# A change to a kernel

A Trainium2 kernel in raw Bass. Each change is traced through the code before it is run; then its result is given, and at the end why.

## The inputs

From the reference program:

~~~python
kernel_name = 'mk_hybrid_d2_jaxref_r8_3f3c28'
~~~

The reference program's inputs, by name, type and shape:

~~~text
L0_attn_a_x: float32 [4, 1024, 128]
L0_attn_a_W_in: float32 [128, 128]
L0_attn_a_b_in: float32 [128]
L0_attn_a_log_A: float32 [16, 8]
L0_attn_a_B_p: float32 [16, 8]
L0_attn_a_C_p: float32 [16, 8]
L0_attn_a_W_out: float32 [128, 128]
L0_attn_a_b_out: float32 [128]
L0_attn_a_gamma: float32 [128]
L0_attn_a_beta: float32 [128]
L0_attn_b_Wq: float32 [128, 128]
L0_attn_b_bq: float32 [128]
L0_attn_b_Wk: float32 [128, 128]
L0_attn_b_bk: float32 [128]
L0_attn_b_Wv: float32 [128, 128]
L0_attn_b_bv: float32 [128]
L0_ffn_gate: float32 [128, 8]
L0_ffn_experts_w1: float32 [8, 128, 512]
L0_ffn_experts_w2: float32 [8, 512, 128]
L0_ffn_experts_w3: float32 [8, 128, 512]
L1_attn_a_Wq: float32 [128, 128]
L1_attn_a_bq: float32 [128]
L1_attn_a_Wk: float32 [128, 128]
L1_attn_a_bk: float32 [128]
L1_attn_a_Wv: float32 [128, 128]
L1_attn_a_bv: float32 [128]
L1_attn_a_Wp: float32 [128, 128]
L1_attn_a_bp: float32 [128]
L1_attn_a_rel_bias_table: float32 [32, 16]
L1_attn_b_w_qkv: float32 [128, 3072]
L1_attn_b_w_out: float32 [1024, 128]
L1_attn_b_ln_g: float32 [128]
L1_attn_b_ln_b: float32 [128]
L1_attn_b_mem_beta: float32 [1, 16, 1, 1]
L1_ffn_w_router: float32 [128, 4]
L1_ffn_w_v: float32 [4, 128, 1024]
L1_ffn_w_proj: float32 [4, 512, 128]
~~~

## The kernel

This version passes the check below. Parts that the changes do not touch are left out, as marked.

~~~python
from contextlib import ExitStack
import concourse.bass as bass
from concourse import mybir
F32 = mybir.dt.float32
U32 = mybir.dt.uint32
I32 = mybir.dt.int32
ALU = mybir.AluOpType
ACT = mybir.ActivationFunctionType
AX_X = mybir.AxisListType.X
P = 128
BATCH, SEQ = 4, 1024
NT = BATCH * SEQ // P
CT = 4
CHUNK = CT * P
# ... lines 15 to 19 left out
    def sb(self, name, shape, dt=F32):
        return self.ctx.enter_context(self.nc.sbuf_tensor(f"{self.prefix}_{name}", shape, dt))
    def ps(self, name, shape, dt=F32):
# ... lines 23 to 45 left out
def bl(ap, n):
    return ap.unsqueeze(2).to_broadcast([ap.shape[0], ap.shape[1], n])
# ... lines 48 to 73 left out
        last = nc.vector.bn_stats(raw[:, k, :], tile_of(g.X, c * CT + k))
    ch.link(last)
    for k in range(CT):
        last = nc.vector.bn_aggr(g.mv4[:, k, :], raw[:, k, :])
    ch.link(last)
    return nc.vector.tensor_copy(g.MV[:, bass.ds(c * CT, CT), :], g.mv4[:])
def ssm_layer(nc, g, x, w_in_t, b_in, log_a, b_p, c_p, w_out_t, b_out, gamma, beta):
    with ExitStack() as ctx:
# ... lines 82 to 101 left out
        made, params_turned, params_ready, e_ready, setup = (s.sem(n) for n in ("made", "params_turned", "params_ready", "e_ready", "setup"))
# ... lines 103 to 110 left out
        with nc.Block() as block:
# ... lines 112 to 123 left out
            def _(pool):
                nc.gpsimd.memset(g.ident[:], 0.0).then_inc(made, 1)
# ... lines 126 to 142 left out
            def _(act):
# ... lines 144 to 163 left out
                def copy_turned(c):
# ... lines 165 to 167 left out
                    nc.scalar.activation(xt[:, c % 2, :], ps_t[c % 2][:], ACT.Copy).then_inc(xt_ready, 1)
# ... lines 169 to 211 left out
            def _(pe):
# ... lines 213 to 229 left out
                def output(c):
                    pe.wait_ge(y_ready, c + 1)
                    for k in range(CT):
                        last = nc.tensor.matmul(ps_o[c % 2][:, k, :], y[:, c % 2, k * P:k * P + P], woc[:], start=False, stop=True,
                                                skip_group_check=True)
# ... lines 235 to 237 left out
                nc.tensor.transpose(ps_o[1][:, 0, 0:4], params[:], g.ident[0:4, 0:4]).then_inc(params_turned, 1)
# ... lines 239 to 256 left out
            def _(dve):
# ... lines 258 to 272 left out
                def constants():
# ... lines 274 to 281 left out
                    nc.vector.tensor_copy(decay[:], cols[:, 4:5].to_broadcast([P, CHUNK])).then_inc(setup, 1)
                    dve.wait_ge(setup, 5)
                def scan(c):
# ... lines 285 to 289 left out
                    first = 0.0 if c % 2 == 0 else y[:, 0, CHUNK - 1:CHUNK]
                    nc.vector.tensor_tensor_scan(y[:, c % 2, :], decay[:], bh[:, c % 2, :], first, ALU.mult, ALU.add).then_inc(y_ready, 1)
# ... lines 292 to 351 left out
def expert_layer(nc, g, name, experts, top, weights, gate_w, up_of, down, result=None):
# ... lines 353 to 356 left out
    SLOTS = K + E - 1
# ... lines 358 to 362 left out
    with ExitStack() as ctx:
# ... lines 364 to 371 left out
        first = s.sb("first", [P, NT])
# ... lines 373 to 379 left out
        tiles, done, start = s.sb("tiles", [P, E]), s.sb("done", [P, E]), s.sb("start", [P, E])
# ... lines 381 to 388 left out
        sums, codes = s.sb("sums", [P, top, SLOTS]), s.sb("codes", [P, top, SLOTS])
        held, past_mid, tok, second, spare = (s.sb(n, [P, SLOTS]) for n in ("held", "past_mid", "tok", "second", "spare"))
# ... lines 391 to 401 left out
        ps = s.ps("ps", [P, 8, 512])
# ... lines 403 to 409 left out
        S = {n: s.sem(n) for n in names}
# ... lines 411 to 422 left out
        with nc.Block() as block:
            @block.sync
            def _(sp):
# ... lines 426 to 435 left out
                if result is not None:
                    for c in range(NC_):
                        if pool_adds(c):
                            sp.wait_ge(S["x_ready"], c + 1 if top == 2 else c // 2 + 1)
# ... lines 440 to 444 left out
            def _(pool):
# ... lines 446 to 469 left out
                pool.sem_inc(S["made"], 1)
# ... lines 471 to 488 left out
                for c in range(NC_):
                    if pool_adds(c):
# ... lines 491 to 500 left out
                        nc.gpsimd.tensor_tensor(xc, xc, got[:, top - 1, c * CT:c * CT + CT, :], ALU.add).then_inc(S["x_ready"], 1)
            @block.scalar
            def _(act):
# ... lines 504 to 506 left out
                nc.scalar.activation(gate_wide[:, 0:E], gate_w[:], ACT.Copy).then_inc(S["gate_ready"], 1)
                def logits_copied(b):
                    act.wait_ge(S["lg_ready"], 4 * b + 4)
                    nc.scalar.activation(turned_lg[:, b, :], ps[:, 4 + b, :], ACT.Copy).then_inc(S["lg_copied"], 1)
                for c in range(NC_):
# ... lines 512 to 514 left out
                    nc.scalar.activation(xt[:, c % 4, :], ps[:, c % 4, :], ACT.Copy).then_inc(S["xt_ready"], 1)
# ... lines 516 to 519 left out
                nc.scalar.activation(later_bf[:], later[:], ACT.Copy).then_inc(S["later_ready"], 1)
# ... lines 521 to 528 left out
                def turned_rows(n):
                    act.wait_ge(S["x_turned"], n + 1)
                    nc.scalar.activation(xst[:, n % 2, :], ps[:, 4, 0:P], ACT.Copy).then_inc(S["xst_ready"], 1)
# ... lines 532 to 536 left out
                def up_weights(n):
                    e = nc.values_load(table_e[0:1, n:n + 1], engines=(mybir.EngineType.Activation,), min_val=0, max_val=E - 1,
                                       skip_runtime_bounds_check_because="table_e counts the experts that end before a slot and is cut at E - 1 by VectorE")
                    if n >= WS:
                        act.wait_ge(S["u_ready"], n - WS + 1)
                    nc.scalar.activation(up_w[:, n % WS, :], up_of(e), ACT.Copy).then_inc(S["up_copied"], 1)
# ... lines 543 to 560 left out
            def _(pe):
# ... lines 562 to 604 left out
                def turn_rows(n):
# ... lines 606 to 608 left out
                    nc.tensor.transpose(ps[:, 4, 0:P], xs[:, n % XS, :], g.ident[:]).then_inc(S["x_turned"], 1)
# ... lines 610 to 627 left out
                for n in range(SLOTS):
# ... lines 629 to 635 left out
                    up(n, CHUNK, 2 + n % 2).then_inc(S["u_ready"], 1)
# ... lines 637 to 644 left out
            def _(dve):
# ... lines 646 to 712 left out
                nc.vector.tensor_copy(token_at[:], tok[:]).then_inc(S["table_ready"], 1)
# ... lines 714 to 717 left out
                nc.vector.tensor_tensor(result_at[:], tok[:], spare[:], ALU.add).then_inc(S["place_ready"], 1)
# ... lines 719 to 723 left out
                def hidden(n):
                    dve.wait_ge(S["silu_ready"], n + 1)
                    dve.wait_ge(S["u_ready"], n + 1)
# ... lines 727 to 750 left out
                def measure(c):
                    if pool_adds(c):
                        dve.wait_ge(S["x_ready"], c + 1 if top == 2 else c // 2 + 1)
# ... lines 754 to 768 left out
def landmark_layer(nc, g, wq, bq, wk, bk, wv, bv):
# ... lines 770 to 775 left out
    with ExitStack() as ctx:
# ... lines 777 to 783 left out
        nmx, sums, rs = s.sb("nmx", [P, NT, 2]), s.sb("sums", [P, NT, 2]), s.sb("rs", [P, NT, 2])
# ... lines 785 to 792 left out
        loaded, made, spread = (s.sem(n) for n in ("loaded", "made", "spread"))
# ... lines 794 to 802 left out
        with nc.Block() as block:
# ... lines 804 to 834 left out
            def _(act):
                nc.scalar.activation(std[:], g.MV[:, :, 1], ACT.Sqrt, bias=g.eps[:, 0:1]).then_inc(std_ready, 1)
                def copy_xt(c):
                    act.wait_ge(turned, c + 1)
                    nc.scalar.activation(xt[:, c // 2 % 2, c % 2, :], ps_o[:].rearrange("p a b -> p (a b)"), ACT.Copy).then_inc(xt_ready, 1)
# ... lines 840 to 846 left out
                def copy_eqt(k):
# ... lines 848 to 851 left out
                    nc.scalar.activation(eqt[:, b % 2, h * CT:h * CT + CT, :], ps_t[:], ACT.Copy).then_inc(eqt_ready, 1)
# ... lines 853 to 864 left out
            def _(pe):
# ... lines 866 to 879 left out
                def sum_tile(n):
# ... lines 881 to 892 left out
                    nc.tensor.transpose(ps_t[:, n % CT, :], eq[:, n % 4, :], g.ident[:]).then_inc(summed, 1)
# ... lines 894 to 915 left out
                nc.tensor.matmul(ps_sum[:, 1, 0:3 * P], g.ones[0:1, :], brow[:].rearrange("p a b -> p (a b)"), start=True, stop=True).then_inc(spread, 1)
# ... lines 917 to 943 left out
            def _(dve):
# ... lines 945 to 947 left out
                for c in range(AHEAD):
# ... lines 949 to 952 left out
                    if c == 0:
                        dve.wait_ge(spread, 1)
                        nc.vector.tensor_copy(bias[:], ps_sum[:, 1, 0:3 * P]).then_inc(spread, 1)
                dve.wait_ge(spread, 2)
# ... lines 957 to 1017 left out
def causal_layer(nc, g, wq, bq, wk, bk, wv, bv, wp, bp, table, wq_sw, bq_sw, wk_sw, bk_sw, rope, onehot):
    H, D = 16, 8
# ... lines 1020 to 1135 left out
    with ExitStack() as ctx:
# ... lines 1137 to 1157 left out
        pt = s.sb("pt", [P, 8, CHUNK])
        ysb, yrs = s.sb("ysb", [P, 2, CHUNK]), s.sb("yrs", [P, TB, G4])
        yy = s.sb("yy", [P, TB, P])
        oT = s.sb("oT", [P, SEQ])[:]
# ... lines 1162 to 1167 left out
        ps = s.ps("ps", [P, 8, 512])
# ... lines 1169 to 1187 left out
        st_ready, bias_added, p_ready, pv_done = (s.sem(n) for n in ("st_ready", "bias_added", "p_ready", "pv_done"))
# ... lines 1189 to 1200 left out
        with nc.Block() as block:
            @block.sync
            def _(sp):
# ... lines 1204 to 1223 left out
                def stack(u):
# ... lines 1225 to 1229 left out
                    heads = slice(gr * G4, gr * G4 + G4)
                    q_rows = dram_pieces[0][b % 2].rearrange("a d h t -> (a d) h t")[:, heads]
                    k_rows = dram_pieces[1][b % 2].rearrange("d c h t -> (d c) h t")[:, heads]
                    sp.dma_start(stacks[0:KD, u % 3, 0], q_rows.unsqueeze(1).to_broadcast([NP * D, NP, G4, SEQ])).then_inc(stacks_loaded[u % 3], 16)
                    for a in range(NP):
                        sp.dma_start(stacks[a * NP * D:(a + 1) * NP * D, u % 3, 1], k_rows).then_inc(stacks_loaded[u % 3], 16)
# ... lines 1236 to 1244 left out
                sp.dma_start(dram_toeplitz, bass.AP(dram_bias.tensor, P - 1, [[384, H], [-1, P], [1, W2]])).then_inc(toeplitz_stored, 16)
# ... lines 1246 to 1248 left out
            def _(pool):
# ... lines 1250 to 1257 left out
                nc.gpsimd.memset(vp[:, :, :, :, D:D + 1], 1.0).then_inc(filled, 1)
# ... lines 1259 to 1292 left out
            def _(act):
                nc.scalar.activation(norm_std[:], g.MV[:, :, 1], ACT.Sqrt, bias=g.eps[:, 0:1]).then_inc(std_ready, 1)
                def turn_bias(gr, n):
                    heads = slice(gr * G4 // 2, gr * G4 // 2 + G4 // 2)
                    turned = slot_row(n).rearrange("p (h r w) -> p r h w", r=2, w=W2)
                    act.wait_ge(slot_filled, n + 1)
                    nc.scalar.activation(bias_kp[:, 0, heads], turned[:, 0], ACT.Copy).then_inc(bias_copied, 1)
                    nc.scalar.activation(bias_kd[:, heads], turned[:, 1], ACT.Copy).then_inc(bias_copied, 1)
                    act.wait_ge(bias_rest1, gr + 1)
                    nc.scalar.activation(bias_kp[:, 1, heads], bias_rest[:, gr], ACT.Copy).then_inc(bias2, 1)
                def turn_x(b, n):
                    act.wait_ge(slot_filled, n + 1)
                    nc.scalar.activation(xt[:], slot_row(n), ACT.Copy).then_inc(xt_ready, 1)
                    act.wait_ge(xt_ready, b + 1)
                    act.sem_inc(slot_free[n % 2], 1)
                def split(b, side, part):
# ... lines 1309 to 1312 left out
                    for h, cols in enumerate(halves_of(b)):
                        if part == 0:
                            act.wait_ge(full_ready, projected(b, side, (h + 1) * len(parts_of(b)) // len(halves_of(b)) - 1))
                            nc.scalar.activation(piece[:, 0, cols], full[:, cols], ACT.Copy).then_inc(piece1, 1)
                        if part == 2:
                            act.wait_ge(rest1, pieces_made(b, side, h))
                            nc.scalar.activation(piece[:, 1, cols], full[:, cols], ACT.Copy).then_inc(piece2, 1)
                def values(b, n):
                    act.wait_ge(slot_filled, n + 1)
                    nc.scalar.activation(vp[:, b % 2, :, :, 0:D], slot(n).rearrange("p a (t h d) -> p (a t) h d", t=CT, d=D), ACT.Copy).then_inc(vp_ready, 1)
                    act.wait_ge(vp_ready, b + 1)
                    act.sem_inc(slot_free[n % 2], 1)
                def scores(u, bi, j0):
                    lo, mid, hi = span(*blocks[bi])
                    c0 = blocks[bi][0] * CHUNK
                    for j in range(j0, j0 + 2):
# ... lines 1329 to 1337 left out
                        nc.scalar.activation(pt[:, i % 8, lo - c0:hi - c0], ps[:, tile_bank(i), lo - c0:hi - c0], ACT.Exp, scale=SCALE).then_inc(p_ready, 1)
                def copy_y(u, bi):
# ... lines 1340 to 1343 left out
                    nc.scalar.activation(ysb[:, k % 2, :], ps[:, 7, :], ACT.Copy).then_inc(y_copied, 1)
                def turn_y(b, n):
                    act.wait_ge(slot_filled, n + 1)
                    nc.scalar.activation(oT, slot_row(n), ACT.Copy).then_inc(oT_ready, 1)
# ... lines 1348 to 1351 left out
            def _(pe):
# ... lines 1353 to 1356 left out
                nc.tensor.transpose(ps[:, S0, 0:5], brows[:], g.ident[0:5, 0:5]).then_inc(brows_turned, 1)
                pe.wait_ge(table_loaded, 16 * 2)
                pe.wait_ge(filled, 2)
                nc.tensor.matmul(ps[0:H, 0, 0:384], table_sb[:, :], pick_sb, start=True, stop=True).then_inc(slot_filled, 1)
# ... lines 1361 to 1405 left out
                def lower(u, n):
                    pe.wait_ge(m_ready, u + 1)
                    claim(n)
                    nc.tensor.transpose(slot_row(n)[0:ROWS, 0:P], m_all[:], g.ident[:]).then_inc(slot_filled, 1)
                def scores(u, bi, j0):
# ... lines 1411 to 1419 left out
                    for j in range(j0, j0 + 2):
                        i = u * NS + bi * G4 + j
                        if i >= NSB:
                            pe.wait_ge(p_ready, i - NSB + 1)
# ... lines 1424 to 1430 left out
                def products(u, bi):
# ... lines 1432 to 1440 left out
                    for j in range(G4):
                        i = u * NS + bi * G4 + j
                        pe.wait_ge(p_ready, i + 1)
                        nc.tensor.matmul(ps[32 * j:32 * j + D + 1, 7, lo - c0:hi - c0], vp[:, b % 2, kt, gr * G4 + j, :], pt[:, i % 8, lo - c0:hi - c0],
                                         start=(kt == 0), stop=(kt == 4 * q4 + 3), skip_group_check=True).then_inc(pv_done, 1)
# ... lines 1446 to 1457 left out
                def out(b, n):
                    pe.wait_ge(oT_ready, b + 1)
                    claim(n)
                    for h in range(2):
                        for k in range(CT):
                            last = nc.tensor.matmul(slot(n)[:, h, k * P:k * P + P], oT[:, h * CHUNK + k * P:h * CHUNK + k * P + P], w[:, 5, :],
# ... lines 1464 to 1468 left out
            def _(dve):
                ch = Chain(dve, chain)
                nc.vector.tensor_copy(ident_bf[:], g.ident[:]).then_inc(ident_ready, 1)
# ... lines 1472 to 1474 left out
                def turn_x(b, n):
                    if b == 0:
# ... lines 1477 to 1480 left out
                        nc.vector.tensor_copy(bias_rows, ps[0:H, 0, 0:384]).then_inc(bias_made, 1)
# ... lines 1482 to 1486 left out
                        nc.vector.tensor_copy(bv_wide[:], bv_col.to_broadcast([P, P])).then_inc(bv_spread, 1)
# ... lines 1488 to 1521 left out
                def turn_bias(gr, n):
                    heads = slice(gr * G4 // 2, gr * G4 // 2 + G4 // 2)
                    turned = slot_row(n).rearrange("p (h r w) -> p r h w", r=2, w=W2)
                    dve.wait_ge(bias_copied, 2 * gr + 2)
                    nc.vector.tensor_tensor(bias_rest[:, gr], turned[:, 0], bias_kp[:, 0, heads], ALU.subtract).then_inc(bias_rest1, 1)
# ... lines 1527 to 1529 left out
                    nc.vector.tensor_tensor(bias_kp[:, 2, heads], bias_rest[:, gr], bias_kp[:, 1, heads], ALU.subtract).then_inc(bias_split, 1)
# ... lines 1531 to 1571 left out
                def gather_y(u, n):
# ... lines 1573 to 1577 left out
                    ch.link(nc.vector.reciprocal(yrs[:], turned[:, :, :, D]))
                    nc.vector.tensor_tensor(yy[:, :, gr * G4 * D:gr * G4 * D + G4 * D].rearrange("p t (j d) -> p t j d", d=D),
                                            turned[:, :, :, 0:D], yrs[:].unsqueeze(3).to_broadcast([P, TB, G4, D]), ALU.mult).then_inc(yy_ready, 1)
                    dve.wait_ge(yy_ready, u + 1)
                    dve.sem_inc(slot_free[n % 2], 1)
                def out(b, n):
# ... lines 1584 to 1589 left out
                    if b == BATCH - 1:
# ... lines 1591 to 1600 left out
def memory_layer(nc, g, wq, wk, wv, w_out, ln_g, ln_b, mem_beta, rope):
    H, D, SEG = 16, 64, 32
    W = SEQ // SEG
    QH = 4
    NQ = H // QH
    PB = QH // 2
# ... lines 1607 to 1613 stand in the diff
    with ExitStack() as ctx:
        s = Scope(nc, ctx, "im")
        norm = Norm(nc, g, s)
        w2 = s.sb("w2", [P, 2, H // 2, P])
        wv_s = s.sb("wv", [P, H * D])
        wo = s.sb("wo", [P, H // 2, P])
        lncol = s.sb("lncol", [P, 2])
        cs = s.sb("cs", [P, 2, SEG])
        mask = s.sb("mask", [P, PB, SEG])
        gate = s.sb("gate", [P, 3, H])
        xn = s.sb("xn2", [P, 2, CT, P])
        XT = s.sb("xt_all", [P, W, BATCH * SEG])
        ee, rr, below = s.sb("ee", [P, 4 * P]), s.sb("rr", [P, 4 * P]), s.sb("below", [P, 4 * P])
        t1, t2, mates = s.sb("t1", [P, 4 * P]), s.sb("t2", [P, 2, 4 * P]), s.sb("mates", [P, 2, 4 * P])
        rope_qk = s.sb("rope_qk", [P, 2, 2 * PB, P])
        el = s.sb("el", [P, 3, 2 * PB, P])
        mem = s.sb("mem", [P, NQ, BATCH, PB, E1])
        lift = s.sb("lift", [P, NQ, 2, QH * D])
        uu = s.sb("uu", [P, 2, QH, E1])
# ... lines 1633 to 1640 stand in the diff
        raw = s.sb("raw", [P, BATCH, 6])
# ... lines 1642 to 1652 stand in the diff
        def both_banks(first, width):
            return ps[:, 0:2, first:first + width]
        def pairs(ap):
            return ap.rearrange("p (e k) d -> p e k d", e=2)
        def over(ap, n):
            return ap.rearrange("p (e k) -> p e k", e=2).unsqueeze(3).to_broadcast([P, 2, PB, n])
        def sorted_heads(ap):
            return ap.rearrange("p (k e) d -> p e k d", e=2)
        prev_view, num_view = (both_banks(c, PB * E1).rearrange("p e (k d) -> p e k d", k=PB) for c in (PR, NU))
        score_view = both_banks(SC, PB * SEG)
        def values_of(j):
            return lift[:, j % NQ, 0].rearrange("p (h d) -> p h d", h=QH)
        parts = [(i, PB * q) for i in range(W // 4) for q in range(NQ)]
        products, added_in, stats_in = {}, {}, {}
        for p, (i, first) in enumerate(parts):
            for b in range(BATCH):
                slot = GROUP * (i + 1) + 4 + (2 * first + b) // (1 if i < W // 4 - 2 else 2)
                if i == W // 4 - 1:
                    slot = N + 1 + first // PB
                products.setdefault(slot, []).append((p, b))
            added_in[slot + 1] = p
            if p % NQ == NQ - 1 and i < W // 4 - 1:
                for b in range(BATCH):
                    stats_in[slot + 2 + b] = (i, b)
        adds_by = [sum(at <= k for at in added_in) for k in range(N + 7)]
        def idle(*_):
            pass
        with nc.Block() as block:
            @block.sync
            def _(sp):
# ... lines 1683 to 1690 left out
                for k in range(N):
# ... lines 1692 to 1697 left out
            def _(pool):
                nc.gpsimd.memset(mask[:], 0.0).then_inc(S["made"], 1)
                for b in range(BATCH):
                    pool.wait_ge(S["made"], b + 1)
                    nc.gpsimd.affine_select(out=mask[32 * b:32 * b + 32], in_=mask[32 * b:32 * b + 32], compare_op=ALU.is_ge, fill=-1.0e30,
                                            base=0, pattern=[[0, PB], [-1, SEG]], channel_multiplier=1).then_inc(S["made"], 1)
                pool.wait_ge(S["made"], 5)
                nc.gpsimd.memset(mem[:], 0.0).then_inc(S["made"], 1)
                pool.wait_ge(S["made"], 6)
                nc.gpsimd.memset(mem[:, :, :, :, D:E1], -1.0e-6).then_inc(S["made"], 1)
# ... lines 1708 to 1732 stand in the diff
                    pool.wait_ge(S["ab_used"], k + 1)
                    pool.wait_ge(mates_ready[k % 2], 32 * (k // 2 + 1))
                    nc.gpsimd.tensor_tensor(rope_qk[:, k % 2].rearrange("p a b -> p (a b)"), t1[:], mates[:, k % 2, :], ALU.subtract).then_inc(S["rope_ready"], 1)
                def features(k):
                    pool.wait_ge(S["below_exp"], k + 1)
                    if k >= 3:
                        pool.wait_ge(S["recalled"], k - 2)
                    nc.gpsimd.tensor_tensor(el[:, k % 3].rearrange("p a b -> p (a b)"), ee[:], rr[:], ALU.add).then_inc(S["el_ready"], 1)
                for k in range(N + 3):
# ... lines 1742 to 1748 stand in the diff
            def _(act):
                norm.act_std(act)
                act.wait_ge(S["rows_loaded"], 32)
                for c in range(2 * BATCH):
                    b, h = c // 2, c % 2
                    act.wait_ge(S["turned"], c + 1)
                    nc.scalar.activation(XT[:, h * 16:h * 16 + 16, b * SEG:b * SEG + SEG], ps[:, 2 + c % 2, :].rearrange("p (w t) -> p w t", t=SEG), ACT.Identity,
                                         scale=lncol[:, 0:1], bias=lncol[:, 1:2]).then_inc(S["xt_ready"], 1)
                act.wait_ge(S["gate_loaded"], 16)
                nc.scalar.activation(gate[:, 1, :], gate[:, 0, :], ACT.Exp, scale=-1.0)
                nc.scalar.activation(gate[:, 2, :], gate[:, 0, :], ACT.Exp).then_inc(S["g_ready"], 1)
                def copy_out(j):
                    act.wait_ge(S["weighed"], j + 1)
# ... lines 1762 to 1768 stand in the diff
                        act.wait_ge(S["el_ready"], k)
                    nc.scalar.activation(below[:], b_qk, ACT.Relu, scale=-1.0).then_inc(S["below_ready"], 1)
                    nc.scalar.activation(rr[:], b_qk, ACT.Relu).then_inc(S["er_ready"], 1)
                    act.wait_ge(S["below_ready"], k + 1)
                    nc.scalar.activation(ee[:], below[:], ACT.Exp, scale=-1.0).then_inc(S["below_exp"], 1)
                def recall(j):
                    act.wait_ge(S["nm_ready"], j + 1)
                    if j:
                        act.wait_ge(S["pn_ready"], j)
                    for h in range(QH):
                        last = nc.scalar.activation(pe_[:, h, :], s1[:, h, :], ACT.Exp, bias=nm[:, h:h + 1], accum_out=sm[:, j % 2, h:h + 1])
                    last.then_inc(S["p_ready"], 1)
                def lift_out(k):
                    act.wait_ge(S["lift_ready"], k + 1)
                    if k >= NQ:
                        act.wait_ge(S["weighed"], k - NQ + 1)
                    nc.scalar.activation(lift[:, k % NQ].rearrange("p a b -> p (a b)"), b_lift, ACT.Copy).then_inc(S["lifted"], 1)
                for k in range(-1, N + 5):
                    if 0 <= k - 4 < N:
                        copy_out(k - 4)
                    if 0 <= k < N:
                        lift_out(k)
                    if k + 1 < N:
                        features(k + 1)
                    if 0 <= k - 2 < N:
                        recall(k - 2)
            @block.tensor
            def _(pe):
                def for_heads(fn):
                    for blk in range(PB):
                        for b in range(BATCH):
                            for parity in range(2):
                                last = fn(slice(D * parity, D * parity + D), parity, blk, b, slice(SEG * b, SEG * b + SEG))
                    return last
                def score(j):
                    r = j % 2
                    pe.wait_ge(S["rope_ready"], j + 1)
                    if j:
                        pe.wait_ge(S["m1_ready"], j)
                    for_heads(lambda half, bank, blk, b, tok: nc.tensor.matmul(ps[tok, bank, SC + blk * SEG:SC + blk * SEG + SEG], rope_qk[half, r, blk, tok], rope_qk[half, r, PB + blk, tok],
                                                                               start=True, stop=True, skip_group_check=True)).then_inc(S["scored"], 1)
                def weigh(j):
                    pe.wait_ge(S["m1_ready"], j + 1)
                    if LEARNED:
# ... lines 1813 to 1825 stand in the diff
                    if j >= NQ:
                        pe.wait_ge(S["mem_ready"], j - NQ + 1)
                    for_heads(lambda half, bank, blk, b, tok: nc.tensor.matmul(ps[tok, bank, PR + blk * E1:PR + blk * E1 + E1], el[half, r, PB + blk, tok], mem[half, q, b, blk, :],
                                                                               start=True, stop=True, skip_group_check=True))
                def num(j):
                    q, r = j % NQ, j % 3
                    for_heads(lambda half, bank, blk, b, tok: nc.tensor.matmul(ps[tok, bank, NU + blk * E1:NU + blk * E1 + E1], el[half, r, blk, tok], mem[half, q, b, blk, :],
                                                                               start=True, stop=True, skip_group_check=True)).then_inc(S["recalled"], 1)
                def lift_values(k):
                    q = k % NQ
                    if k:
                        pe.wait_ge(S["lifted"], k)
                    nc.tensor.matmul(b_lift[:, 0:QH * D], XT[:, k // NQ, :], wv_s[:, q * QH * D:(q + 1) * QH * D], start=True, stop=True)
                def project(k):
                    q = k % NQ
# ... lines 1841 to 1843 left out
                    x = XT[:, k // NQ, :]
                    for i in range(2):
                        for n in range(PB):
                            c = (i * PB + n) * P
                            last = nc.tensor.matmul(b_qk[:, c:c + P], w2[:, i, q * PB + n, :], x, start=True, stop=True)
# ... lines 1849 to 1855 stand in the diff
                    for f in range(first, first + PB):
                        last = nc.tensor.matmul(b_out[:, b // 2, b % 2, :], oT[:, i % 2, f, b].rearrange("p s t -> p (s t)"), wo[:, f, :], start=(f == first), stop=(f == first + PB - 1))
                    last.then_inc(S["out_ready"], 1)
                def learn(j):
                    r = j % 2
                    pe.wait_ge(S["u_ready"], j + 1)
                    pe.wait_ge(S["lifted"], j + 1)
                    if j:
                        pe.wait_ge(S["mem_ready"], j)
                        pe.wait_ge(S["ot_copied"], j)
                    if adds_by[j + 3]:
                        pe.wait_ge(S["x_ready"], adds_by[j + 3])
                    keys = lift[:, j % NQ, 1].rearrange("p (n f) -> p n f", f=P)
                    for blk in range(PB):
                        for parity in range(2):
                            half = slice(D * parity, D * parity + D)
                            for b in range(BATCH):
                                tok = slice(SEG * b, SEG * b + SEG)
                                nc.tensor.matmul(b_up[half, b, blk * E1:blk * E1 + E1], keys[tok, blk, half], uu[tok, r, PB * parity + blk, :],
                                                 start=True, stop=False, skip_group_check=True)
                            for b in range(BATCH):
                                tok = slice(SEG * b, SEG * b + SEG)
                                last = nc.tensor.matmul(b_up[half, b, blk * E1:blk * E1 + D], keys[tok, blk, half], values_of(j)[tok, 2 * blk + parity, :],
                                                        start=False, stop=True, skip_group_check=True)
                    last.then_inc(S["upd_ready"], 1)
                def lift_keys(k):
                    pe.wait_ge(S["el_ready"], k + 1)
# ... lines 1883 to 1889 stand in the diff
                        pe.wait_ge(S["xt_ready"], c - 1)
                    for n in range(CT):
                        last = nc.tensor.transpose(ps[:, 2 + c % 2, n * P:n * P + P], xn[:, c % 2, n, :], g.ident[:])
                    last.then_inc(S["turned"], 1)
                pe.wait_ge(S["xt_ready"], 2 * BATCH)
                pe.wait_ge(S["loaded"], 80)
                for k in range(-1, N + 5):
                    if 0 <= k - 2 < N:
                        score(k - 2)
                        prev(k - 2)
                    if 0 <= k < N:
                        lift_values(k)
                    if 0 <= k - 4 < N:
                        weigh(k - 4)
                    if 0 <= k - 2 < N:
                        num(k - 2)
                    if 0 <= k < N:
                        lift_keys(k)
                    if k + 1 < N:
# ... lines 1909 to 1914 left out
            def _(dve):
                norm.dve_rstd(dve)
                for c in range(2 * BATCH):
                    if c >= 2:
                        dve.wait_ge(S["turned"], c - 1)
                    for n in range(CT):
                        t = c * CT + n
# ... lines 1922 to 1928 stand in the diff
                nc.vector.reciprocal(share[:], gate[:, 2, :]).then_inc(S["share_ready"], 1)
                dve.wait_ge(S["loaded"], 80)
                seg = lambda ap: ap.rearrange("p (n t) -> p n t", t=SEG)
                tab = lambda i: bc(cs[:, i, :], 4 * P // SEG)
                def remember(j):
                    dve.wait_ge(S["upd_ready"], j + 1)
                    m = mem[:, j % NQ].rearrange("p b k e -> p b (k e)")
# ... lines 1936 to 1945 left out
                def shares(j):
                    dve.wait_ge(S["p_ready"], j + 1)
                    nc.vector.reciprocal(rs[:], sm[:, j % 2]).then_inc(S["rsum_ready"], 1)
                def scale_p(j):
                    dve.wait_ge(S["rsum_ready"], j + 1)
                    nc.vector.tensor_tensor(pn[:], pe_[:], bl(rs[:], SEG), ALU.mult).then_inc(S["pn_ready"], 1)
# ... lines 1952 to 1958 stand in the diff
                    dve.wait_ge(S["recalled"], j + 1)
                    nc.vector.scalar_tensor_tensor(s1[:].rearrange("p (e k) t -> p e (k t)", e=2), score_view, SCALE, bc(mask[:].rearrange("p k t -> p (k t)"), 2),
                                                   ALU.mult, ALU.add).then_inc(S["s1_ready"], 1)
                    nc.vector.reciprocal(rd[:].rearrange("p (e k) -> p e k", e=2), prev_view[:, :, :, D]).then_inc(S["rd_ready"], 1)
                    dve.wait_ge(S["s1_ready"], j + 1)
                    nc.vector.tensor_reduce(nm[:], s1[:], AX_X, ALU.max, negate=True).then_inc(S["nm_ready"], 1)
                    dve.wait_ge(S["rd_ready"], j + 1)
                    nc.vector.scalar_tensor_tensor(dn[:].rearrange("p (e k) -> p e k", e=2), num_view[:, :, :, D], -1.0e-6,
                                                   gate[:, 1, q * QH:q * QH + QH].rearrange("p (k e) -> p e k", e=2), ALU.add, ALU.mult).then_inc(S["den_ready"], 1)
                    if 2 <= j < LEARNED:
                        dve.wait_ge(S["upd_ready"], j - 1)
                    nc.vector.tensor_tensor(pairs(uu[:, r, :, 0:D]), prev_view[:, :, :, 0:D], over(rd[:], D), ALU.mult).then_inc(S["u_ready"], 1)
                    dve.wait_ge(S["den_ready"], j + 1)
                    nc.vector.reciprocal(dn[:], dn[:]).then_inc(S["dn_ready"], 1)
                    dve.wait_ge(S["dn_ready"], j + 1)
                    if j >= 2:
                        dve.wait_ge(S["weighed"], j - 1)
                    nc.vector.tensor_tensor(sorted_heads(m1[:, r]), num_view[:, :, :, 0:D], over(dn[:], D), ALU.mult).then_inc(S["m1_ready"], 1)
                def add(p):
                    tile = parts[p][0]
                    dve.wait_ge(S["out_ready"], BATCH * (p + 1))
                    if p:
                        dve.wait_ge(S["x_ready"], p)
                    rows = g.X[:, tile:NT:SEQ // P, :].rearrange("p (c d) f -> p c d f", c=2)
                    nc.vector.tensor_tensor(rows, rows, b_out, ALU.add).then_inc(S["x_ready"], 1)
                def row_stats(i, b):
                    dve.wait_ge(S["x_ready"], NQ * (i + 1))
                    nc.vector.bn_stats(raw[:, b, :], g.X[:, i + b * (SEQ // P), :]).then_inc(S["stats"], 1)
                def row_sums(i, b):
                    dve.wait_ge(S["stats"], BATCH * i + b + 1)
                    nc.vector.bn_aggr(g.MV[:, i + b * (SEQ // P), :], raw[:, b, :])
# ... lines 1990 to 1995 stand in the diff
                        cosines(k)
                    if 0 <= k - 3 < N:
                        shares(k - 3)
# ... lines 1999 to 2006 stand in the diff
                        row_stats(*stats_in[k])
                    if 0 <= k - 2 < N:
                        recall(k - 2)
                for b in range(BATCH):
                    row_stats(W // 4 - 1, b)
                for b in range(BATCH):
# ... lines 2013 to 2016 left out
def build(nc, a, out):
    with ExitStack() as ctx:
# ... lines 2019 to 2022 left out
        g.ident, g.ones = s.sb("ident", [P, P]), s.sb("ones", [P, P])
        g.eps, g.iota8 = s.sb("eps", [P, 1]), s.sb("iota8", [P, 8])
        g.stored = s.sem("stored")
        E0, E1 = a["L0_ffn_gate"].shape[1], a["L1_ffn_w_router"].shape[1]
# ... lines 2027 to 2053 left out
        layers = [
            lambda: ssm_layer(nc, g, *(a["L0_attn_a_" + n] for n in ("x", "W_in", "b_in", "log_A", "B_p", "C_p", "W_out", "b_out", "gamma", "beta"))),
# ... lines 2056 to 2069 left out
def shape_constants():
    import math
    import numpy as np
    T, D = 1024, 8
    inv = (1.0 / 10000.0 ** (np.arange(0, D, 2, dtype=np.float32) / D)).astype(np.float32)
# ... lines 2075 to 2096 left out
def kernel(**inputs):
# ... lines 2098 to 2104 left out
    for name in ("Wq", "bq", "Wk", "bk"):
        m = _np.asarray(inputs["L1_attn_a_" + name])
        laid["L1_attn_a_" + name + "_swapped"] = m.reshape(m.shape[:-1] + (16, 2, 4))[..., ::-1, :].reshape(m.shape)
# ... lines 2108 to 2114 left out
    for name in laid:
        arr = _np.ascontiguousarray(laid[name])
        arrays[f"in_{name}_dram"] = arr
        aps[name] = nc.dram_tensor(f"in_{name}_dram", arr.shape, _mybir.dt.from_np(arr.dtype), kind="ExternalInput").ap()
# ... lines 2119 to 2122 left out
~~~

## The check

Each version is built for the chip and then run in the instruction-level simulator with its race detector on. The run must end, and the outputs must be finite and agree with the reference within bounds. A version can fail by a data race, a semaphore race, a deadlock, NaN or inf, wrong values, a read of memory that it has not written, or a refusal by the build. The simulator fills memory that was never written with NaN and refuses most reads of bytes that still belong to an earlier tile.

## Change 1, to the kernel above

~~~diff
--- before.py
+++ after.py
@@ -1607,7 +1607,7 @@
     SCALE = D ** -0.5
     E1 = D + 1
     PR, NU, SC = 0, PB * E1, 2 * PB * E1
-    UP, OT = 4, 192
+    UP, OT, OUT = 4, 192, 256
     N = W * NQ
     LEARNED = N - NQ
     GROUP = 4 * NQ
@@ -1633,8 +1633,8 @@
         rd, dn = s.sb("rd", [P, QH]), s.sb("dn", [P, QH])
         s1 = s.sb("s1", [P, QH, SEG])
         pe_, pn, pt = s.sb("pe_", [P, QH, SEG]), s.sb("pn", [P, QH, SEG]), s.sb("pt", [P, QH, SEG])
-        pt_e = s.sb("pt_e", [P, 2, QH, BATCH, SEG])
-        own, share, own_g = s.sb("own", [P, BATCH, SEG]), s.sb("share", [P, H]), s.sb("own_g", [P, NQ, QH, BATCH, SEG])
+        pt_g = s.sb("pt_g", [P, 2, QH, SEG])
+        share, sorted_share = s.sb("share", [P, H]), s.sb("sorted_share", [P, NQ, QH])
         nm, sm, rs = s.sb("nm", [P, QH]), s.sb("sm", [P, 2, QH]), s.sb("rs", [P, QH])
         m1 = s.sb("m1", [P, 2, QH, D])
         oT = s.sb("ot", [P, 2, H // 2, BATCH, 4, SEG])
@@ -1642,11 +1642,11 @@
         ps = s.ps("ps", [P, 8, 512])
         b_qk, b_lift = ps[:, 2, :], ps[:, 3, :]
         b_up = ps[:, UP:UP + BATCH, 0:PB * E1]
-        b_ot = ps[:, UP:UP + PB, OT:OT + P]
-        b_out = ps[:, UP + 2:UP + 4, OT:OT + 2 * P].rearrange("p c (d f) -> p c d f", f=P)
+        b_ot = ps[:, UP:UP + BATCH, OT:OT + PB * SEG]
+        b_out = ps[:, UP + 2:UP + 4, OUT:OUT + 2 * P].rearrange("p c (d f) -> p c d f", f=P)
         names = ("rows_loaded", "gate_loaded", "loaded", "made", "g_ready", "setup", "xn_ready", "turned", "xt_ready", "proj_ready", "t2_ready", "mates_even", "mates_odd",
                  "ab_used", "below_ready", "er_ready", "below_exp", "el_ready", "rope_ready", "lift_ready", "lifted", "scored", "recalled", "s1_ready", "rd_ready", "nm_ready",
-                 "u_ready", "den_ready", "dn_ready", "m1_ready", "p_ready", "share_ready", "own_gated", "rsum_ready", "pn_ready", "pt_ready", "pte_ready",
+                 "u_ready", "den_ready", "dn_ready", "m1_ready", "p_ready", "share_ready", "share_sorted", "rsum_ready", "pn_ready", "pt_ready", "ptg_ready",
                  "upd_ready", "mem_ready", "weighed", "ot_copied", "out_ready", "x_ready", "stats")
         S = {n: s.sem(n) for n in names}
         mates_ready = (S["mates_even"], S["mates_odd"])
@@ -1708,25 +1708,16 @@
                 pool.wait_ge(S["made"], 7)
                 nc.gpsimd.memset(uu[:, :, :, D:E1], -1.0).then_inc(S["made"], 1)
                 pool.wait_ge(S["made"], 8)
-                nc.gpsimd.memset(own[:], 0.0).then_inc(S["made"], 1)
-                for b in range(BATCH):
-                    pool.wait_ge(S["made"], 9 + b)
-                    nc.gpsimd.memset(own[SEG * b:SEG * b + SEG, b, :], 1.0).then_inc(S["made"], 1)
-                pool.wait_ge(S["made"], 13)
                 pool.wait_ge(S["share_ready"], 1)
                 for q in range(NQ):
-                    for e in range(2):
-                        shape = [P, PB, BATCH, SEG]
-                        gated = nc.gpsimd.tensor_tensor(own_g[:, q, e * PB:e * PB + PB], own[:].unsqueeze(1).to_broadcast(shape),
-                                                        share[:, q * QH + e:q * QH + QH:2].unsqueeze(2).unsqueeze(3).to_broadcast(shape), ALU.mult)
-                gated.then_inc(S["own_gated"], 1)
-                pool.wait_ge(S["own_gated"], 1)
-                def spread(j):
+                    gated = nc.gpsimd.tensor_copy(sorted_share[:, q].rearrange("p (e k) -> p k e", e=2), share[:, q * QH:q * QH + QH].rearrange("p (k e) -> p k e", e=2))
+                gated.then_inc(S["share_sorted"], 1)
+                pool.wait_ge(S["share_sorted"], 1)
+                def gate_p(j):
                     pool.wait_ge(S["pt_ready"], j + 1)
                     if j >= 2:
                         pool.wait_ge(S["weighed"], j - 1)
-                    shape = [P, QH, BATCH, SEG]
-                    nc.gpsimd.tensor_tensor(pt_e[:, j % 2], pt[:].unsqueeze(2).to_broadcast(shape), own_g[:, j % NQ], ALU.mult).then_inc(S["pte_ready"], 1)
+                    nc.gpsimd.tensor_tensor(pt_g[:, j % 2], pt[:], bl(sorted_share[:, j % NQ], SEG), ALU.mult).then_inc(S["ptg_ready"], 1)
                 def rotate(k):
                     if k >= 2:
                         pool.wait_ge(S["scored"], k - 1)
@@ -1742,7 +1733,7 @@
                     if k < N:
                         features(k)
                     if 0 <= k - 3 < N:
-                        spread(k - 3)
+                        gate_p(k - 3)
                     if k < N:
                         rotate(k)
             @block.scalar
@@ -1762,7 +1753,7 @@
                     w, q = j // NQ, j % NQ
                     if j >= 2 * GROUP and j % GROUP == 0:
                         act.wait_ge(S["out_ready"], 4 * NQ * (j // GROUP - 1))
-                    nc.scalar.activation(oT[:, w // 4 % 2, q * PB:q * PB + PB, :, w % 4, :], b_ot.rearrange("p n (b t) -> p n b t", t=SEG), ACT.Copy).then_inc(S["ot_copied"], 1)
+                    nc.scalar.activation(oT[:, w // 4 % 2, q * PB:q * PB + PB, :, w % 4, :], b_ot.rearrange("p b (n t) -> p n b t", t=SEG), ACT.Copy).then_inc(S["ot_copied"], 1)
                 def features(k):
                     act.wait_ge(S["proj_ready"], k + 1)
                     if k:
@@ -1813,13 +1804,15 @@
                         pe.wait_ge(S["mem_ready"], min(j + 1, LEARNED))
                     if j:
                         pe.wait_ge(S["ot_copied"], j)
-                    pe.wait_ge(S["pte_ready"], j + 1)
+                    if adds_by[j + 4]:
+                        pe.wait_ge(S["x_ready"], adds_by[j + 4])
+                    pe.wait_ge(S["ptg_ready"], j + 1)
                     for n in range(PB):
-                        nc.tensor.matmul(ps[:, UP + n, OT:OT + P], m1[:, j % 2, 2 * n:2 * n + 2, :].rearrange("p h d -> p (h d)"), g.ident[:], start=True, stop=False, skip_group_check=True)
-                    for n in range(PB):
-                        for e in range(2):
-                            last = nc.tensor.matmul(ps[D * e:D * e + D, UP + n, OT:OT + P], values_of(j)[:, 2 * n + e, :], pt_e[:, j % 2, PB * e + n].rearrange("p b t -> p (b t)"),
-                                                    start=False, stop=True, skip_group_check=True)
+                        heads = [(b, e, slice(SEG * b, SEG * b + SEG), ps[D * e:D * e + D, UP + b, OT + SEG * n:OT + SEG * n + SEG]) for b in range(BATCH) for e in range(2)]
+                        for b, e, tok, out in heads:
+                            nc.tensor.matmul(out, m1[tok, j % 2, 2 * n + e, :], g.ident[tok, tok], start=True, stop=False, skip_group_check=True)
+                        for b, e, tok, out in heads:
+                            last = nc.tensor.matmul(out, values_of(j)[tok, 2 * n + e, :], pt_g[tok, j % 2, PB * e + n, :], start=False, stop=True, skip_group_check=True)
                     last.then_inc(S["weighed"], 1)
                 def prev(j):
                     q, r = j % NQ, j % 3
@@ -1849,7 +1842,7 @@
                     last.then_inc(S["proj_ready"], 1)
                 def product(k, p, b):
                     i, first = parts[p]
-                    pe.wait_ge(S["ot_copied"], GROUP * i + 3 * NQ + first // PB + 1)
+                    pe.wait_ge(S["ot_copied"], min(k - 3, N))
                     pe.wait_ge(S["mem_ready"], min(k - 3, LEARNED))
                     if p:
                         pe.wait_ge(S["x_ready"], p)
@@ -1883,7 +1876,7 @@
                     for n in range(PB):
                         last = nc.tensor.transpose(b_lift[:, QH * D + n * P:QH * D + n * P + P], el[:, k % 3, PB + n, :], g.ident[:])
                     last.then_inc(S["lift_ready"], 1)
-                pe.wait_ge(S["made"], 13)
+                pe.wait_ge(S["made"], 8)
                 for c in range(2 * BATCH):
                     pe.wait_ge(S["xn_ready"], c + 1)
                     if c >= 2:
@@ -1922,7 +1915,7 @@
                         last = nc.vector.tensor_scalar(xn[:, c % 2, n, :], g.X[:, t, :], g.MV[:, t, 0:1], norm.RS[:, t:t + 1], ALU.subtract, ALU.mult)
                     last.then_inc(S["xn_ready"], 1)
                 dve.wait_ge(S["g_ready"], 1)
-                dve.wait_ge(S["made"], 13)
+                dve.wait_ge(S["made"], 8)
                 nc.vector.tensor_scalar(gate[:, 1, :], gate[:, 1, :], 1.0, -1.0, ALU.add, ALU.mult)
                 nc.vector.tensor_scalar_add(gate[:, 2, :], gate[:, 2, :], 1.0).then_inc(S["setup"], 1)
                 dve.wait_ge(S["setup"], 1)
@@ -1952,7 +1945,7 @@
                 def turn_p(j):
                     dve.wait_ge(S["pn_ready"], j + 1)
                     if j:
-                        dve.wait_ge(S["pte_ready"], j)
+                        dve.wait_ge(S["ptg_ready"], j)
                     nc.vector.transpose(pt[:].rearrange("p a b -> p (a b)"), pn[:].rearrange("p a b -> p (a b)")).then_inc(S["pt_ready"], 1)
                 def recall(j):
                     q, r = j % NQ, j % 2
@@ -1990,6 +1983,8 @@
                 for k in range(N + 6):
                     if 0 <= k - 4 < LEARNED:
                         remember(k - 4)
+                    if k in added_in:
+                        add(added_in[k])
                     if k < N:
                         sines(k)
                     if k < N:
@@ -1999,8 +1994,6 @@
                     if 0 <= k - 3 < N:
                         scale_p(k - 3)
                         turn_p(k - 3)
-                    if k in added_in:
-                        add(added_in[k])
                     if k - 1 in stats_in:
                         row_sums(*stats_in[k - 1])
                     if k in stats_in:
~~~

### Trace

1. Hunks in order.
- `OUT = 256` added: `b_out` moves to columns 256:512 of banks 6, 7.
- `pt_e`, `own`, `own_g` replaced by `pt_g` [P,2,4,32] and `sorted_share` [P,4,4]; SBUF shrinks.
- `b_ot` becomes banks 4..7, columns 192:256; semaphores renamed `share_sorted`, `ptg_ready`.
- GpSimd: five `made` increments removed; copies fill `sorted_share`; `gate_p` replaces `spread`.
- `copy_out` reads `b_ot` as "p b (n t)".
- `weigh`: new `x_ready` wait; per-batch row-tiled matmuls into bank 4+b.
- `product`: `ot_copied` wait becomes `min(k - 3, N)`.
- TensorE and VectorE wait for `made` at 8; `turn_p` waits on `ptg_ready`.
- `add` moves up, directly behind `remember`.

2. Constants: W=32, NQ=4, PB=2, E1=65, N=128, LEARNED=124, GROUP=16. Columns in banks 4..7: `b_up` 0:130, `b_ot` 192:256, `b_out` 256:512 (banks 6, 7). They are disjoint and within 512.

3. `made` count: mask memset 1, four selects reach 5, `mem` memsets 6 and 7, `uu` memset 8. The new waits for 8 are the final value.

4. `sorted_share`: output "p (e k) -> p k e", input "p (k e) -> p k e", so position e·2+k holds head 2k+e. The old `own_g[:, q, e*PB+k]` took `share[q*4+e+2k]`, the same head. All 16 columns are written before `pool.wait_ge(S["share_sorted"], 1)`. Each Q7 core stays on its own partitions; all operands are SBUF. `gate_p(j)` waits for `pt_ready` j+1 and `weighed` j−1 (slot j%2 last read by `weigh(j-2)`); `turn_p(j)` waits for `ptg_ready` j before overwriting `pt`.

5. `weigh` values. First matmul: lhsT `m1[tok, r, 2n+e, :]` is [32,64], rhs `g.ident[tok, tok]` [32,32], output [64,32] at partitions 64e, bank 4+b: the transposed `m1` of batch b. Second: `values_of(j)[tok, 2n+e, :]` [32,64] against `pt_g[tok, r, 2e+n, :]` [32,32], which equals the diagonal block that `own` selected. Both operands start at partition 32b. `copy_out` maps bank b, column n·32+t to `oT[.., n, b, .., t]`, shape [P,2,4,32] on both sides.

6. Written-bits: does one start clear another open group? The Trainium skill, "PSUM — Partial Sum Buffer", states that a first matmul clears the bits, not the data, of its bank on the quadrants it writes. For n=0 the eight starts hit (bank 4+b, quadrants 0-1) and (bank 4+b, quadrants 2-3), all distinct; the eight accumulations follow before n=1 starts. n=1 clears bits of a finished group and leaves its data. Each row tile b has its own bank, as that page demands for different row tiles.

7. Tables. For i=0, p=0 (first 0): slots 20..23, `added_in[24]=0`; p=1: 24..27, add at 28; p=2: add at 32; p=3: 32..35, add at 36. For i=6: slots 116+(2·first+b)//2, p=24: 116,116,117,117, add 118; then adds 120, 122, 124. For i=7: slots 129..132, adds 130..133. `adds_by` has 135 entries; the largest new index is 127+4=131.

8. New hazard: `weigh` writes and `copy_out` reads banks 6, 7, which `product` writes and `add` reads. The lines that call `learn` and `product` in the TensorE loop (1909 to 1914) are left out; they follow `project`, so they stand after `weigh(k-4)` in step k. `product`'s wait on `mem_ready` `min(k-3, LEARNED)` is met by `remember(k-4)`, which needs `learn(k-4)`.

9. `product` against `copy_out` (TensorE write, ScalarE read). At step 20, `ot_copied` ≥ 17 means `copy_out(16)` is complete, the reader of `weigh(16)` issued in that step. `copy_out(17)` needs `weighed` 18, from step 21, whose matmuls follow the product's in program order. The old data need was 16i+13+first/2: i=0 needs 13..16 against 17; i=6, step 116 needs 109 against 113; i=7, step 129 needs 125 against 126, step 132 needs 128 against 128. Data is covered throughout.

10. `weigh` against `add` (TensorE write, VectorE read). `add(0)` runs in VectorE step 24 after `out_ready` ≥ 4, the product of step 23. `weigh(19)`, step 23, precedes that product on TensorE, and matmuls complete in order. `weigh(20)`, step 24, waits for `x_ready` ≥ `adds_by[24]` = 1. Closed. Tail: `weigh(126)` at step 130 waits for `adds_by[130]`=29, `add(28)`; `weigh(127)` waits for 30. `add(29)` needs product step 130, after `weigh(126)`.

11. `copy_out` against `add` (ScalarE read, VectorE read, which also collide). `copy_out(19)`: product (0,3) of step 23 waits for `ot_copied` ≥ 20 before `out_ready` reaches 4, so it is complete before `add(0)`. `copy_out(20)` needs `weighed` 21, behind the `x_ready` wait of step 10. At step 132 the wait for 128 covers `copy_out(127)` before `add(31)`; `add(30)` needs product step 131, waiting for 128. Both directions are ordered.

12. `copy_out` against `remember` in banks 6, 7. `remember(j)` precedes `weigh(j)` through `mem_ready` j+1. `remember(j+1)` needs `upd_ready` j+2, and `learn(j+1)` waits for `ot_copied` ≥ j+1, which is `copy_out(j)`. `learn(j+1)` against `copy_out(j+1)`: the latter comes after `remember(j+1)`. `learn(j)` writes `b_up` after `ot_copied` j, and no `weigh(j)` has run yet.

13. Product groups and written-bits. Each `product` opens and closes its two matmuls back to back, so no `weigh` start falls inside. Finished products at 256:512 keep their data while `weigh` clears bits; `add` only reads. `learn` groups are likewise contiguous.

14. Deadlock from the new `x_ready` wait? `weigh(20)` needs `add(0)`. VectorE step 24 runs `remember(20)` first, needing `upd_ready` 21, which `weigh(20)` already needed via `mem_ready` 21; then `add(0)` needs only step 23's product. In the old position it would have sat behind `scale_p`/`turn_p`; now it does not. `product` step 23 needs `copy_out(19)`: ScalarE step 23 begins with it; earlier ScalarE work in step 22 is `copy_out(18)`, `lift_out(22)`, `features(23)`, `recall(20)`, fed by TensorE step 22, VectorE step 22 and GpSimd step 22. `weigh(j+1)` already waited for the same count, so no cycle appears. Tail: `add(28)` at step 130 has no `remember` before it and needs product 129, waiting for `ot_copied` 126 after `weigh(125)`.

15. Neighbours of the moved `add`. `row_stats` waits on `x_ready` explicitly; `add(p)` waits for `x_ready` p. `add(4)` at step 40 rewrites tile rows 1, while `row_stats(0, b)` reads rows 0. `add(3)` at 36 precedes `row_stats(0,0)` at slot 37.

16. Legality. Row tile 32b with a 64-column output at partition 0 or 64 mirrors the position rule of the Trainium skill, "TensorE: Matmul & The Clock Gate": operand and output start partitions at multiples of 32, fp32 outputs of 32 columns within one bank. A product (full rows) next to a row-tiled `weigh` in banks 6, 7 is separated by at least the following step's `score`, `prev` and waits on one side and by the `ot_copied` wait on the other.

17. Weighing. No fault was found. The riskiest new access is `weigh` writing and `copy_out` reading banks 6, 7 beside `add`; it is closed by `pe.wait_ge(S["x_ready"], adds_by[j + 4])` and `pe.wait_ge(S["ot_copied"], min(k - 3, N))`. A residual risk is a bank conflict tied to the omitted call order. The version is expected to pass.

Verdict before the run: it passes the check (chance of passing: 80 in 100).

### Result

The version passed the check. It also gave the right result on a Trainium2 chip.

## Why change 1 passed

A near version failed with a data race:

~~~text
PsumBankConflict: PSUM bank conflict (core 0): PE WRITE(im_ps) and the earlier PE WRITE(im_ps) both use PSUM bank 4, partitions 0-31, and nothing orders them: the earlier instruction is PE instruction #6633 and engine PE is only synchronized with PE instructions through #6597. PSUM collision: two Tensor Engine matmuls from different row tiles (stationary operands at SBUF partitions 0 and 32, tiling mode 32x64) write the same PSUM bank quadrant (partitions 0-63 and 0-63) without ordering. The PE array runs different row tiles of one tiling mode concurrently; on trn2 this is NRT error 1004 (PSUM_COLLISION) at 4 or more fp32 columns per matmul and silently wrong sums at 1-2 columns.
[cut]
~~~

From that version to this one (the hunks that bear on the fault; 2 others are left out):

~~~diff
--- before.py
+++ after.py
@@ -1608,5 +1608,5 @@
     E1 = D + 1
     PR, NU, SC = 0, PB * E1, 2 * PB * E1
-    UP, OT = 4, 192
+    UP, OT, OUT = 4, 192, 256
     N = W * NQ
     LEARNED = N - NQ
@@ -1643,6 +1643,6 @@
         b_qk, b_lift = ps[:, 2, :], ps[:, 3, :]
         b_up = ps[:, UP:UP + BATCH, 0:PB * E1]
-        b_ot = ps[:, UP:UP + PB, OT:OT + P]
-        b_out = ps[:, UP + 2:UP + 4, OT:OT + 2 * P].rearrange("p c (d f) -> p c d f", f=P)
+        b_ot = ps[:, UP:UP + BATCH, OT:OT + PB * SEG]
+        b_out = ps[:, UP + 2:UP + 4, OUT:OUT + 2 * P].rearrange("p c (d f) -> p c d f", f=P)
         names = ("rows_loaded", "gate_loaded", "loaded", "made", "g_ready", "setup", "xn_ready", "turned", "xt_ready", "proj_ready", "t2_ready", "mates_even", "mates_odd",
                  "ab_used", "below_ready", "er_ready", "below_exp", "el_ready", "rope_ready", "lift_ready", "lifted", "scored", "recalled", "s1_ready", "rd_ready", "nm_ready",
@@ -1754,5 +1754,5 @@
                     if j >= 2 * GROUP and j % GROUP == 0:
                         act.wait_ge(S["out_ready"], 4 * NQ * (j // GROUP - 1))
-                    nc.scalar.activation(oT[:, w // 4 % 2, q * PB:q * PB + PB, :, w % 4, :], b_ot.rearrange("p n (b t) -> p n b t", t=SEG), ACT.Copy).then_inc(S["ot_copied"], 1)
+                    nc.scalar.activation(oT[:, w // 4 % 2, q * PB:q * PB + PB, :, w % 4, :], b_ot.rearrange("p b (n t) -> p n b t", t=SEG), ACT.Copy).then_inc(S["ot_copied"], 1)
                 def features(k):
                     act.wait_ge(S["proj_ready"], k + 1)
@@ -1805,13 +1805,13 @@
                     if j:
                         pe.wait_ge(S["ot_copied"], j)
+                    if adds_by[j + 4]:
+                        pe.wait_ge(S["x_ready"], adds_by[j + 4])
                     pe.wait_ge(S["ptg_ready"], j + 1)
                     for n in range(PB):
-                        nc.tensor.matmul(ps[:, UP + n, OT:OT + P], m1[:, j % 2, 2 * n:2 * n + 2, :].rearrange("p h d -> p (h d)"), g.ident[:], start=True, stop=False, skip_group_check=True)
-                    for n in range(PB):
-                        for b in range(BATCH):
-                            tok = slice(SEG * b, SEG * b + SEG)
-                            for e in range(2):
-                                last = nc.tensor.matmul(ps[D * e:D * e + D, UP + n, OT + SEG * b:OT + SEG * b + SEG], values_of(j)[tok, 2 * n + e, :], pt_g[tok, j % 2, PB * e + n, :],
-                                                        start=False, stop=True, skip_group_check=True)
+                        heads = [(b, e, slice(SEG * b, SEG * b + SEG), ps[D * e:D * e + D, UP + b, OT + SEG * n:OT + SEG * n + SEG]) for b in range(BATCH) for e in range(2)]
+                        for b, e, tok, out in heads:
+                            nc.tensor.matmul(out, m1[tok, j % 2, 2 * n + e, :], g.ident[tok, tok], start=True, stop=False, skip_group_check=True)
+                        for b, e, tok, out in heads:
+                            last = nc.tensor.matmul(out, values_of(j)[tok, 2 * n + e, :], pt_g[tok, j % 2, PB * e + n, :], start=False, stop=True, skip_group_check=True)
                     last.then_inc(S["weighed"], 1)
                 def prev(j):
@@ -1843,5 +1843,5 @@
                 def product(k, p, b):
                     i, first = parts[p]
-                    pe.wait_ge(S["ot_copied"], GROUP * i + 3 * NQ + first // PB + 1)
+                    pe.wait_ge(S["ot_copied"], min(k - 3, N))
                     pe.wait_ge(S["mem_ready"], min(k - 3, LEARNED))
                     if p:
~~~

Row-tiling `weigh` by batch puts four row tiles on the PE array, with stationary operands `values_of(j)[tok, ...]` at partitions 0, 32, 64 and 96. The rule is stated by the Trainium skill, "PSUM — Partial Sum Buffer", and repeated by the message: two matmuls from different row tiles of one tiling mode must not write the same bank and quadrant unordered, because program order does not separate them.

The near version wrote to `ps[D * e:D * e + D, UP + n, OT + SEG * b:...]`. With n=0, e=0, batches 0 and 1 both land in bank 4, partitions 0-63. That matches the message: "stationary operands at SBUF partitions 0 and 32, tiling mode 32x64". Bank 4, partitions 0-63 and the operand starts 0 and 32 single out this pair inside `weigh`; the message does not say for which `j`.

The passing version writes to `ps[D * e:D * e + D, UP + b, OT + SEG * n:...]`, one bank per row tile. That carries `b_ot` into banks 6 and 7 beside `b_out`, so `OUT = 256` keeps the columns apart. Two waits order the bank users: `pe.wait_ge(S["x_ready"], adds_by[j + 4])` and `pe.wait_ge(S["ot_copied"], min(k - 3, N))`. No run shown has the new banks without those waits. The separate chip run gave the right result.

The trace in hindsight. Step 6 decided it: "Each row tile b has its own bank". Steps 9 to 11 closed the new sharing of banks 6 and 7.

Step 15's "`add(4)` at step 40 rewrites tile rows 1" stands: for p=4 (i=1, first=0) the slots are 16·2+4+b = 36..39, so the add is at 40. Step 16 is false at the tail in "at least the following step's `score`, `prev` and waits": in steps 130 and 131 `k - 2` has reached N, so neither call runs before `weigh(126)` and `weigh(127)`. There the `x_ready` wait orders them behind the products of steps 129 and 130.

Steps 8 to 11, 14 and 16 rested on the left-out place of `learn` and `product` in the TensorE loop. The pass settles the doubt in step 17 about that call order for this schedule.

To carry over. When a matmul is split into row tiles by slicing operands at partitions 32b, check that each row tile writes its own PSUM bank or quadrant, or that writes from different row tiles of one tiling mode to the same bank and quadrant are ordered. Then recheck every other reader and writer of the banks the output has spread into.
